# A change to a kernel

A Trainium2 kernel in raw Bass. Each change is traced through the code before it is run; then its result is given, and at the end why.

## The inputs

From the reference program:

~~~python
kernel_name = 'mk_gnn_preln_d1_gnn_r8_7d2c9c'
~~~

The reference program's inputs, by name, type and shape:

~~~text
x: float32 [6250, 128]
src: int32 [100000]
dst: int32 [100000]
edge_type_8: int32 [100000]
node_type_8: int32 [6250]
L0_gnn_Wk: float32 [2, 8, 128, 128]
L0_gnn_Wq: float32 [2, 8, 128, 128]
L0_gnn_Wv: float32 [2, 8, 128, 128]
L0_gnn_Wa: float32 [2, 8, 128, 128]
L0_gnn_pri: float32 [2, 8, 8]
L0_gnn_Watt: float32 [2, 8, 8, 16, 16]
L0_gnn_Wmsg: float32 [2, 8, 8, 16, 16]
L0_gnn_skip: float32 [2, 8]
L0_gnn_ln_g: float32 [2, 128]
L0_gnn_ln_b: float32 [2, 128]
L0_gnn_Wff: float32 [128, 128]
L0_gnn_bff: float32 [128]
~~~

## The kernel

This version passes the check below. Parts that the changes do not touch are left out, as marked.

~~~python
import concourse.bass as bass
from concourse import mybir
from contextlib import ExitStack
F32 = mybir.dt.float32
BF16 = mybir.dt.bfloat16
I32 = mybir.dt.int32
ALU = mybir.AluOpType
ACT = mybir.ActivationFunctionType
AX = mybir.AxisListType
P = 128
N = 6250
E = 100000
D = 128
H = 8
HS = D // H
TN = 8
R = 8
L = 2
NT = 50
NP = NT * P
TT = N // P + TN
AWAY = 1e6
G = 14
GH = G * H
B = 56
U = 4
T = B * G
# ... lines 28 to 32 left out
BIG = 1e30
# ... lines 34 to 50 left out
    c["ident"] = sb("ident", [P, P])
    c["row"] = sb("row_iota", [P, P])
    c["before"] = sb("before", [P, P])
    c["ones"] = sb("ones", [P, P])
    c["tile_mask"] = sb("tile_mask", [GH, G])
    c["head_of_row"] = sb("head_of_row", [GH, H])
    c["head_of_feature"] = sb("head_of_feature", [H, D])
# ... lines 58 to 60 left out
    made, copied = sem("constants_made"), sem("constants_copied")
# ... lines 62 to 89 left out
            g.affine_select(out=c["tile_mask"][:, :], in_=one[0:GH, 0:G], compare_op=ALU.is_ge, fill=0.0,
                            base=0, pattern=[[-H, G]], channel_multiplier=1).then_inc(made, 1)
# ... lines 92 to 94 left out
            g.affine_select(out=c["tile_mask"][:, :], in_=c["tile_mask"][:, :], compare_op=ALU.is_ge,
                            fill=0.0, base=H - 1, pattern=[[H, G]], channel_multiplier=-1).then_inc(made, 1)
# ... lines 97 to 105 left out
            nc.vector.tensor_reduce(c["head_of_row"][:, :],
                                    c["ident"][0:GH, 0:GH].rearrange("p (g h) -> p h g", h=H),
                                    axis=AX.X, op=ALU.add).then_inc(copied, 1)
# ... lines 109 to 115 left out
        sb = lambda n, s, d=F32: st.enter_context(nc.sbuf_tensor(n, s, d))
# ... lines 117 to 119 left out
        ps = st.enter_context(nc.psum_tensor("l_ps", [1, 1], F32))
# ... lines 121 to 160 left out
        sb = lambda n, sh, d=F32: st.enter_context(nc.sbuf_tensor(f"s_{n}", sh, d))
        dst, key = sb("dst", [P, T], I32), sb("key", [P, T], I32)
        dstf, number = sb("dstf", [P, T]), sb("number", [P, T])
        after, diag, same = sb("after", [P, P]), sb("diag", [P, P]), sb("same", [P, P])
        zero, count, run = sb("zero", [P, NT]), sb("count", [P, NT]), sb("run", [P, NT])
        col, rank, total, held, place = (sb(n, [P, 1]) for n in ("col", "rank", "total", "held", "place"))
        idx, key_c, to, to1 = (sb(n, [P, 1], I32) for n in ("idx", "key_c", "to", "to1"))
        ps = st.enter_context(nc.psum_tensor("s_ps", [P, P], F32))
# ... lines 169 to 193 left out
                    def then(ins, wait=True):
                        k[0] += 1
                        ins.then_inc(s["dv"], 1)
                        if wait:
                            dve.wait_ge(s["dv"], at + k[0])
# ... lines 199 to 202 left out
                    then(v.tensor_tensor(after[:, :], c["ones"][:, :], c["before"][:, :], ALU.subtract))
                    then(v.tensor_tensor(after[:, :], after[:, :], c["ident"][:, :], ALU.subtract))
# ... lines 205 to 211 left out
                        then(v.tensor_scalar(diag[:, :], c["ident"][:, :], col[:, 0:1], None, ALU.mult))
# ... lines 213 to 243 left out
                        nc.tensor.matmul(ps[:, :], c["ones"][:, :], diag[:, :], start=True, stop=True).then_inc(s["pe"], 1)
                    pe.wait_ge(s["dv"], 4 + T * C1 + 1)
                    nc.tensor.matmul(ps1[:, :], c["before"][:, :], run[:, NT - 1:NT], start=True, stop=True).then_inc(s["pe"], 1)
# ... lines 247 to 280 left out
def edge_tables(nc, c, sem, x, ntype, edge_dst, edge_key, tab, scratch):
    s = Signals(sem, "tables")
    with ExitStack() as st:
        sb = lambda n, sh, d=F32: st.enter_context(nc.sbuf_tensor(n, sh, d))
# ... lines 285 to 304 left out
        ends_, size, tiles_, upto, shift_ = (sb(f"e_{n}", [P, TN]) for n in ("ends", "size", "tiles", "upto", "shift"))
# ... lines 306 to 311 left out
        ps_before, ps_all = (st.enter_context(nc.psum_tensor(f"e_ps_{n}", [P, 512], F32)) for n in ("before", "all"))
# ... lines 313 to 317 left out
        with nc.Block() as block:
# ... lines 319 to 355 left out
            def _(dve):
                v = nc.vector
                n = [0]
                def did(ins):
                    ins.then_inc(s["dv"], 1)
                    n[0] += 1
                def then(ins):
                    did(ins)
                    dve.wait_ge(s["dv"], n[0])
# ... lines 365 to 392 left out
                    def then(ins):
                        k[0] += 1
                        ins.then_inc(s["order"], 1)
                        dve.wait_ge(s["order"], k[0])
# ... lines 397 to 415 left out
                    then(v.tensor_tensor(order["at"][:, :, :], order["run"][:, :, :], order["all"][:, :, :], ALU.subtract))
                    then(v.tensor_tensor(order["at"][:, :, :], order["at"][:, :, :], per_kind(shift_), ALU.add))
                    then(v.tensor_tensor(flat(order["at"]), flat(order["at"]), ps_before[:, 0:TN * NT], ALU.add))
                    then(v.tensor_tensor(order["at"][:, :, :], order["at"][:, :, :], one_of[:, :, :], ALU.mult))
# ... lines 420 to 458 left out
                did(v.tensor_copy(xr[:, :, D], num[:, :]))
                v.tensor_tensor(xr[:, :, D + 1], cf[:, :], pre[:, :], ALU.add).then_inc(s["slot"], 1)
                by_kind()
                dve.wait_ge(s["lrb_in"], 16 * G)
# ... lines 463 to 468 stand in the diff
                pe.wait_ge(s["dv"], 7)
                t.matmul(ps_s[0:Q, 0:1], c["before"][0:Q, 0:Q], cid[:, W - 1:W], start=True, stop=True).then_inc(s["pe"], 1)
# ... lines 471 to 541 left out
def node_stage(nc, c, s, own, spent, l, tab, scratch, acc, weights, out):
    first, last = l == 0, l == L
    KV, NQ, AG = 3, 3, 4
    ABOUT = 4
    GROUPS = -(-NT // ABOUT)
    HALF_R = R * 2 * HS
    LOADS = 7
    TL = TT // LOADS
    kv_put, q_put, ag_in = own["kv_put"], own["q_put"], own["ag_in"]
    def count(signals, at, times):
        turns = len(signals)
        before = l if signals is not ag_in else l - 1
# ... lines 554 to 560 stand in the diff
        wide = pb("wide", [P, 4, 512])
        ps_ag, ps_lin, ps_turn, ps_out = (pb(n, [P, 512]) for n in ("ps_ag", "ps_lin", "ps_turn", "ps_out"))
# ... lines 563 to 570 left out
        if not first:
# ... lines 572 to 579 stand in the diff
            wa_all = sb("wa_all", [P, TN, D])
# ... lines 581 to 597 left out
        def tiles(of, n):
# ... lines 599 to 605 stand in the diff
                def load(to, of, sm):
                    sp.dma_start(to, of).then_inc(sm, 16)
                if first:
                    for n in range(LOADS):
                        load(xr[:, n * TL:(n + 1) * TL, :], tiles(scratch["rows"], n), rows_in[n])
                if not first:
# ... lines 612 to 619 stand in the diff
                        sp.wait_ge(s["norm"], n + 1)
                        load(scratch["h"][n * P:(n + 1) * P, :], norm[n % NQ][:, :], h_out[n % NQ])
# ... lines 622 to 626 left out
            def _(dve):
                v = nc.vector
                regs = {n: [dve.alloc_register(f"dve_{n}{l}_{k}") for k in range(4)] for n in ("kind", "kind_a")}
# ... lines 630 to 649 stand in the diff
                    dve.wait_ge(s["by_type"], 1)
# ... lines 651 to 654 left out
                if not last:
                    dve.wait_ge(c["relations_in"], 16 * 3 * H * L)
# ... lines 657 to 782 left out
            def _(act):
                a = nc.scalar
                def load(to, of, sm):
                    a.dma_start(to, of).then_inc(sm, 16)
# ... lines 787 to 801 left out
                if not first:
                    for n in range(1, LOADS):
                        load(h[:, n * TL:(n + 1) * TL, :], tiles(scratch["h"], n), rows_in[n])
# ... lines 805 to 810 stand in the diff
                    act.wait_ge(s["ag_ps"], i + 1)
                    if i >= 2:
                        act.wait_ge(s["lin"], i - 1)
                    a.activation(ag_t[i % 2][:, :], ps_ag[:, 0:P], ACT.Copy).then_inc(s["ag_t"], 1)
# ... lines 815 to 819 left out
                def root(k):
                    four = slice(4 * k, 4 * k + 4)
# ... lines 822 to 829 left out
                def rows_turned(i):
# ... lines 831 to 833 left out
                    if first:
                        ins = a.activation(ht[i % 2][:, :], ps_turn[:, 0:P], ACT.Copy)
# ... lines 836 to 871 left out
            @block.tensor
            def _(pe):
# ... lines 874 to 885 stand in the diff
                    if i >= 1:
                        pe.wait_ge(s["ag_t"], i)
                    t.transpose(ps_ag[:, 0:P], ag[i % AG][:, :], c["ident"][:, :]).then_inc(s["ag_ps"], 1)
# ... lines 889 to 909 left out
                def relate(i):
                    pe.wait_ge(s["kv_t"], i + 1)
# ... lines 912 to 918 stand in the diff
                    for k in range(2):
                        for q in range(4):
                            at = slice(q * 32, (q + 1) * 32)
                            ins = t.matmul(wide[:, q, k * HALF_R:(k + 1) * HALF_R], kv_t[i % 2][at, k, :],
                                           bd[k][at, :, :].rearrange("p r f -> p (r f)"), start=True, stop=True)
                    ins.then_inc(s["rel"], 1)
# ... lines 925 to 945 left out
            def _(pool):
                g = nc.gpsimd
                at = lambda ap, i: bass.IndirectOffsetOnAxis(ap=ap[:, i:i + 1], axis=0)
# ... lines 949 to 956 stand in the diff
                                         bounds_check=NP - 1, oob_is_err=False).then_inc(ag_in[i % AG], 16)
                def put_q(i):
# ... lines 959 to 961 left out
                    g.indirect_dma_start(out=scratch["q"][:, :], out_offset=at(tab["slot"], i), in_=q_sb[i % NQ][:, :], in_offset=None,
                                         bounds_check=NP - 1, oob_is_err=False).then_inc(q_put[i % NQ], 16)
# ... lines 964 to 991 left out
                        pool.wait_ge(kv_put[u], count(kv_put, u, len(range(u, TT, KV))))
# ... lines 993 to 999 stand in the diff
    AHEAD = 2 * U
    fours = [range(FOUR * k, min(G, FOUR * (k + 1))) for k in range(NF)]
    with ExitStack() as st:
        sb = lambda n, sh, d=F32: st.enter_context(nc.sbuf_tensor(f"g{l}_{n}", sh, d))
        pb = lambda n, sh: st.enter_context(nc.psum_tensor(f"g{l}_{n}", sh, F32))
        ids = [sb(f"ids{u}", [P, U * G], I32) for u in range(2)]
        rows = [sb(f"rows{j}", [P, G, 2 * D]) for j in range(U)]
        qw = [sb(f"qw{u}", [P, G, D]) for u in range(2)]
        rank_row = [sb(f"rank_row{u}", [P, G * P], BF16) for u in range(2)]
# ... lines 1009 to 1027 stand in the diff
            with engine.Fori(1, count // U) as i:
                for j in range(U):
                    body(i, j, i * U + j)
# ... lines 1031 to 1047 stand in the diff
                regs = [sp.alloc_register(f"sp_window{l}_{k}") for k in range(4)]
                rank_d = scratch["rank16"].rearrange("(b o w) -> b o w", o=1, w=G * P)
                def ranks(b, u):
                    sp.dma_start(rank_row[u][:, :], rank_d[bass.ds(b, 1), :, :].rearrange("b o w -> (b o) w").to_broadcast([P, G * P])).then_inc(ranks_in[u], 16)
# ... lines 1052 to 1063 left out
                sp.wait_ge(ranks_in[0], (B // 2 + 1) * 16)
            @block.gpsimd
            def _(pool):
                g_ = nc.gpsimd
                def number(first, u):
                    g_.tensor_copy(ids[u][:, :], tab["key"][:, bass.ds(first * G, U * G)]).then_inc(s["ids"], 1)
# ... lines 1070 to 1076 stand in the diff
                        if g == 0 and j == 0:
                            pool.wait_ge(s["ids"], turn + 1)
                            pool.sem_inc(s["go"], 1)
                        g_.indirect_dma_start(out=rows[j][:, g, :], out_offset=None, in_=scratch["kv"][:, :],
                                              in_offset=bass.IndirectOffsetOnAxis(ap=ids[half][:, j * G + g:j * G + g + 1], axis=0)).then_inc(rows_in[2 * j + (g >= EARLY)], 16)
                def eight(first, turn):
                    for n in range(AHEAD):
                        batch(first + n, n % U, n // U, turn + n // U)
                number(0, 0)
# ... lines 1086 to 1095 stand in the diff
                        dve.wait_ge(s["spread"], (b - 1) * NF)
# ... lines 1097 to 1271 stand in the diff
                def sums(b, j, k):
                    if k == 0:
# ... lines 1274 to 1284 stand in the diff
                        pe.wait_ge(s["turned"], b * NF + k - 1)
                    for n, g in enumerate(fours[k]):
                        ins = t.transpose(ps_hot[k % 2][:, n, :], hot_t[j % 2][:, g, :], c["ident"][:, :])
                    ins.then_inc(s["turned_ps"], 1)
                def spread(i, j, b, k):
                    if k == 0:
                        pe.wait_ge(q_in[j % 2], (i * 2 + j // 2 + 1) * 16 * G)
                        pe.wait_ge(s["hot_t"], b + 1)
                    if not (early(b, 1) and k < 2):
                        pe.wait_ge(s["prod"], b * NF + k - 1)
                    for n, g in enumerate(fours[k]):
                        ins = t.matmul(ps_q[k % 2][:, n, :], hot_t[j % 2][:, g, :], qw[j % 2][:, g, :], start=True, stop=True)
# ... lines 1297 to 1348 stand in the diff
                   Wff=Wff, bff=bff)
    dram = lambda n, sh, d=F32: nc.dram_tensor(n, sh, d, kind="Internal").ap()
# ... lines 1351 to 1354 left out
    with ExitStack() as st:
        sb = lambda n, s, d=F32: st.enter_context(nc.sbuf_tensor(n, s, d))
        sem = lambda n: st.enter_context(nc.semaphore(n))
        c = constants(nc, sb, sem, weights)
        tab = dict(key=sb("edge_key_sb", [P, T + U * G], I32), tile_type=sb("tile_type", [1, TT], I32),
# ... lines 1360 to 1371 stand in the diff
        for l in range(L):
            node_stage(nc, c, nodes, put, edges, l, tab, scratch, acc, weights, out)
            edge_stage(nc, c, edges, own(f"edges{l}_rows_in", 2 * U), nodes, l, tab, scratch, acc)
# ... lines 1375 to 1391 left out
~~~

## The check

Each version is built for the chip and then run in the instruction-level simulator with its race detector on. The run must end, and the outputs must be finite and agree with the reference within bounds. A version can fail by a data race, a semaphore race, a deadlock, NaN or inf, wrong values, a read of memory that it has not written, or a refusal by the build. The simulator fills memory that was never written with NaN and refuses most reads of bytes that still belong to an earlier tile.

## Change 1, to the kernel above

~~~diff
--- before.py
+++ after.py
@@ -463,6 +463,9 @@
                 then(v.memset(tab["seam"][:, :, :], 0.0))
                 then(v.tensor_tensor(tab["seam"][:, :, 1:P], lrb[:, :, 1:P], lrb[:, :, 0:P - 1], ALU.subtract))
                 did(v.tensor_scalar(tab["seam"][:, :, 1:P], tab["seam"][:, :, 1:P], -BIG, None, ALU.mult))
+                dve.wait_ge(s["rows_in"], 48)
+                then(v.tensor_scalar(tab["through"][:, :], tab["pass"][:, :], 0.0, None, ALU.is_equal))
+                did(v.tensor_scalar(tab["apart"][:, :], tab["through"][:, :], -1.0, 1.0, ALU.mult, ALU.add))
             @block.tensor
             def _(pe):
                 t = nc.tensor
@@ -554,7 +557,7 @@
         return 16 * (before * len(range(at % turns, TT, turns)) + times)
     rows_in = [s[f"rows_in{n}"] for n in range(LOADS)]
     h_out = [s[f"h_out{u}"] for u in range(NQ)]
-    a_out = [s[f"a_out{u}"] for u in range(2)]
+    a_out = [s[f"a_out{u}"] for u in range(4)]
     with ExitStack() as st:
         sb = lambda n, sh, d=F32: st.enter_context(nc.sbuf_tensor(f"n{l}_{n}", sh, d))
         pb = lambda n, sh: st.enter_context(nc.psum_tensor(f"n{l}_{n}", sh, F32))
@@ -572,8 +575,7 @@
             h = sb("h", [P, TT, D])
             skip, al, by_type = sb("skip", [P, TN]), sb("al", [P, TT]), sb("by_type", [P, TT, TN])
             gain, shift = sb("gain", [P, 1]), sb("shift", [P, 1])
-            recip = [sb(f"recip{u}", [P, ABOUT, H]) for u in range(2)]
-            agg = [sb(f"agg{u}", [P, ABOUT, D]) for u in range(2)]
+            agg = [sb(f"agg{u}", [P, ABOUT, D]) for u in range(4)]
             ag = [sb(f"ag{u}", [P, D]) for u in range(AG)]
             ag_t = [sb(f"ag_t{u}", [P, P]) for u in range(2)]
             act_out = [sb(f"act_out{u}", [P, D]) for u in range(2)]
@@ -599,7 +601,7 @@
             return of[n * TL * P:(n + 1) * TL * P, :].rearrange("(t p) d -> p t d", p=P)
         def pairs(out_):
             return out_[:, 0:2 * P].rearrange("p (a n) -> p a n", a=2)
-        with nc.Block() as block:
+        with nc.Block(no_gpsimd_drain=True) as block:
             @block.sync
             def _(sp):
                 spent.clear(sp)
@@ -612,8 +614,8 @@
                     a_d = scratch["agg"].rearrange("(t p) d -> p t d", p=P)
                     for k in range(GROUPS):
                         n = min(ABOUT, NT - k * ABOUT)
-                        sp.wait_ge(s["agg"], k + 1)
-                        load(a_d[:, k * ABOUT:k * ABOUT + n, :], agg[k % 2][:, 0:n, :], a_out[k % 2])
+                        sp.wait_ge(s["agg_a" if k % 2 else "agg_v"], k // 2 + 1)
+                        load(a_d[:, k * ABOUT:k * ABOUT + n, :], agg[k % 4][:, 0:n, :], a_out[k % 4])
                 def step(i):
                     if real(i + 2) and not last:
                         n = i + 2
@@ -630,20 +632,12 @@
                 if not first:
                     for u in range(AG):
                         v.memset(ag[u][:, :], 0.0).then_inc(s["blank"], 1)
-                    for k in range(GROUPS):
-                        u, n = k % 2, min(ABOUT, NT - k * ABOUT)
+                    for k in range(0, GROUPS, 2):
+                        n = min(ABOUT, NT - k * ABOUT)
                         dve.wait_ge(s["sums_t"], k + 1)
-                        v.tensor_scalar(recip[u][:, 0:n, :], wide[:, 2 + u, :].rearrange("p (g h d) -> p g h d", g=ABOUT, h=H)[:, 0:n, :, 0], 1e-16, None,
-                                        ALU.add).then_inc(s["den"], 1)
-                        dve.wait_ge(s["den"], k + 1)
-                        v.reciprocal(recip[u][:, 0:n, :], recip[u][:, 0:n, :]).then_inc(s["recip"], 1)
-                        if k >= 2:
-                            dve.wait_ge(a_out[u], 16 * (k // 2))
-                        dve.wait_ge(s["recip"], k + 1)
-                        v.tensor_tensor(agg[u][:, 0:n, :].rearrange("p g (h d) -> p g h d", h=H),
-                                        wide[:, u, :].rearrange("p (g h d) -> p g h d", g=ABOUT, h=H)[:, 0:n, :, :],
-                                        recip[u][:, 0:n, :].rearrange("p g (h o) -> p g h o", o=1).to_broadcast([P, n, H, HS]),
-                                        ALU.mult).then_inc(s["agg"], 1)
+                        if k >= 4:
+                            dve.wait_ge(a_out[k % 4], 16 * (k // 4))
+                        v.tensor_copy(agg[k % 4][:, 0:n, :].rearrange("p g d -> p (g d)"), wide[:, k % 4, 0:n * D]).then_inc(s["agg_v"], 1)
                     dve.wait_ge(s["gates"], 1)
                     v.tensor_tensor(by_type[:, :, :], tab["type"][:, :, :],
                                     skip[:, :].rearrange("p (o t) -> p o t", o=1).to_broadcast([P, TT, TN]), ALU.mult).then_inc(s["by_type"], 1)
@@ -805,6 +799,12 @@
                 if last:
                     load(xr[:, :, :], scratch["rows"].rearrange("(t p) d -> p t d", p=P), s["xr"])
                 if not first:
+                    for k in range(1, GROUPS, 2):
+                        n = min(ABOUT, NT - k * ABOUT)
+                        act.wait_ge(s["sums_t"], k + 1)
+                        if k >= 4:
+                            act.wait_ge(a_out[k % 4], 16 * (k // 4))
+                        a.activation(agg[k % 4][:, 0:n, :].rearrange("p g d -> p (g d)"), wide[:, k % 4, 0:n * D], ACT.Copy).then_inc(s["agg_a"], 1)
                     act.wait_ge(s["w_small"], 16 * (7 if last else 3))
                     a.activation(skip[:, :], skip[:, :], ACT.Sigmoid).then_inc(s["gates"], 1)
                 def sums_turned(i):
@@ -874,12 +874,11 @@
                 t = nc.tensor
                 if not first:
                     for k in range(GROUPS):
-                        if k >= 2:
-                            pe.wait_ge(s["agg"], k - 1)
+                        if k >= 4:
+                            pe.wait_ge(s["agg_a" if k % 2 else "agg_v"], k // 2 - 1)
                         for g in range(min(ABOUT, NT - k * ABOUT)):
                             at = (k * ABOUT + g) * P
-                            t.transpose(wide[:, k % 2, g * P:(g + 1) * P], acc[:, 0, at:at + P], c["ident"][:, :])
-                            ins = t.transpose(wide[:, 2 + k % 2, g * P:(g + 1) * P], acc[:, 1, at:at + P], c["ident"][:, :])
+                            ins = t.transpose(wide[:, k % 4, g * P:(g + 1) * P], acc[:, at:at + P], c["ident"][:, :])
                         ins.then_inc(s["sums_t"], 1)
                 def turn_sums(i):
                     pe.wait_ge(ag_in[i % AG], count(ag_in, i, i // AG + 1))
@@ -912,7 +911,8 @@
                     if i == 0:
                         pe.wait_ge(s["built"], 1)
                         if not first:
-                            pe.wait_ge(s["agg"], GROUPS)
+                            pe.wait_ge(s["agg_v"], -(-GROUPS // 2))
+                            pe.wait_ge(s["agg_a"], GROUPS // 2)
                     else:
                         pe.wait_ge(s["kv_a"], 2 * i)
                         pe.wait_ge(s["kv_v"], 2 * i)
@@ -949,8 +949,8 @@
                 def gather(i):
                     if i == 0:
                         pool.wait_ge(s["blank"], AG)
-                        for u in range(2):
-                            pool.wait_ge(a_out[u], 16 * len(range(u, GROUPS, 2)))
+                        for u in range(4):
+                            pool.wait_ge(a_out[u], 16 * len(range(u, GROUPS, 4)))
                     if i >= AG:
                         pool.wait_ge(s["ag_ps"], i - AG + 1)
                     g.indirect_dma_start(out=ag[i % AG][:, :], out_offset=None, in_=scratch["agg"][:, :], in_offset=at(tab["slot"], i),
@@ -993,7 +993,6 @@
 def edge_stage(nc, c, s, rows_in, spent, l, tab, scratch, acc):
     q_in = [s[f"q_in{u}"] for u in range(2)]
     ranks_in = [s[f"ranks_in{u}"] for u in range(2)]
-    TP = G // 2
     EARLY = 8
     FOUR = 4
     NF = -(-G // FOUR)
@@ -1009,19 +1008,23 @@
         hot_t = [sb(f"hot_t{u}", [P, G, P]) for u in range(2)]
         hot = [sb(f"hot{j}", [P, G, P]) for j in range(U)]
         score = sb("score", [P, G, H])
-        fwd, top, m, shifted, exp_t = (sb(n, [GH, P]) for n in ("fwd", "top", "m", "shifted", "exp_t"))
-        ends = sb("ends", [GH, 2, G])
-        carry = [sb(f"carry{u}", [H, G + 1]) for u in range(2)]
-        into, top1, delta, grown = (sb(n, [H, G]) for n in ("into", "top1", "delta", "grown"))
-        into_x = sb("into_x", [H, G, H])
+        fwd, top, shifted, exp_t, upto, total, alpha = (sb(n, [GH, P]) for n in ("fwd", "top", "shifted", "exp_t", "upto", "total", "alpha"))
+        ends = sb("ends", [GH, 4, G])
+        tops, sums_of = sb("tops", [H, T + 1]), sb("sums_of", [H, T + 1])
+        before, joint, coeff, add = (sb(n, [H, G]) for n in ("before", "joint", "coeff", "add"))
+        below, grown, part, share = (sb(n, [H, 2, G]) for n in ("below", "grown", "part", "share"))
+        whole = sb("whole", [H, G])
         seam = sb("seam", [GH, P + 1], BF16)
-        scale = [sb(f"scale{u}", [P, G]) for u in range(2)]
+        same = sb("same", [GH, P + 1], BF16)
+        scale = [sb(f"scale{u}", [P, 2, G]) for u in range(2)]
+        gained = [sb(f"gained{u}", [P, 1]) for u in range(2)]
         ps_q = [pb(f"ps_q{u}", [P, FOUR, D]) for u in range(2)]
         ps_hot = [pb(f"ps_hot{u}", [P, FOUR, P]) for u in range(2)]
-        ps_sum = [pb(f"ps_sum{u}", [P, 2, 2, P]) for u in range(2)]
-        for_dve, for_act = pb("ps_dve", [P, 512]), pb("ps_act", [P, 512])
-        score_t, ends_ps, into_ps = for_dve[0:GH, 0:P], for_dve[0:H, 128:128 + 2 * G], for_dve[0:GH, 160:161]
-        exp_ps, scale_ps = for_act[:, 0:GH], for_act[:, 128:128 + G]
+        ps_sum = [pb(f"ps_sum{u}", [P, FOUR, P]) for u in range(2)]
+        ps_a, ps_b = pb("ps_a", [P, 512]), pb("ps_b", [P, 512])
+        score_t, ends_ps = ps_a[0:GH, 0:P], ps_a[0:H, P:P + 4 * G]
+        alpha_ps, scale_ps = ps_b[:, 0:GH], ps_b[:, P:P + 2 * G]
+        first_top, last_top, first_sum, last_sum = (ends_ps[:, n * G:(n + 1) * G] for n in range(4))
         def over(engine, body, after, count=B):
             for j in range(U):
                 body(0, j, j)
@@ -1031,17 +1034,15 @@
             if after:
                 after()
         def in_flight(i, j, b):
-            whole = isinstance(b, int)
-            return tuple(None if whole and not 0 <= b - n < B else (b - n, (j - n) % U) for n in range(3))
+            whole_ = isinstance(b, int)
+            return tuple(None if whole_ and not 0 <= b - n < B else (b - n, (j - n) % U) for n in range(3))
         def early(b, n):
             return isinstance(b, int) and b < n
         def windows(engine, regs, b, g):
             if g % 4 == 0:
                 engine.reg_load(regs, tab["w0"][0:1, bass.ds(b * NB + g, 4)])
             return engine.snap(regs[g % 4], min_val=0, max_val=N)
-        def pair(k):
-            return range(2 * k, 2 * k + 2)
-        with nc.Block() as block:
+        with nc.Block(no_gpsimd_drain=True) as block:
             @block.sync
             def _(sp):
                 spent.clear(sp)
@@ -1070,7 +1071,7 @@
                 def batch(b, j, half, turn):
                     for g in range(G):
                         if g % FOUR == 0 and not early(b, U):
-                            pool.wait_ge(s["sums"], (b - U) * TP + min(TP, g // 2 + 2))
+                            pool.wait_ge(s["sums"], (b - U) * NF + g // FOUR + 1)
                             pool.sem_inc(s["go"], 1)
                         if g == EARLY and j == U - 1:
                             number(b + 1, 1 - half)
@@ -1086,10 +1087,10 @@
                 eight(0, 0)
                 with pool.Fori(1, B // AHEAD) as i:
                     eight(i * AHEAD, i * 2)
+                pool.wait_ge(s["ids"], B // U + 1)
             @block.vector
             def _(dve):
                 v = nc.vector
-                regs = [dve.alloc_register(f"dve_window{l}_{k}") for k in range(4)]
                 def one_hot(b, u, turn):
                     dve.wait_ge(ranks_in[u], turn * 16)
                     if not early(b, 2):
@@ -1097,175 +1098,176 @@
                         dve.wait_ge(s["turned_ps"], (b - 1) * NF)
                     v.tensor_scalar(hot_t[u][:, :, :].rearrange("p g e -> p (g e)"), rank_row[u][:, :], c["number"][:, 0:1], None,
                                     ALU.is_equal).then_inc(s["hot_t"], 1)
-                def columns(b, j, k):
-                    at_node = [windows(dve, regs, b, g) for g in pair(k)]
-                    dve.wait_ge(s["copied"], b * G + 2 * k + 2)
-                    for g, w in zip(pair(k), at_node):
-                        if not (early(b, 1) and g == 0):
-                            dve.wait_ge(s["column"], b * G + g)
-                        at = acc[:, :, bass.ds(w, 1)]
-                        v.scalar_tensor_tensor(out=at, in0=at, scalar=scale[j % 2][:, g:g + 1], in1=ps_sum[(j * TP + k) % 2][:, g % 2, :, 0:1],
-                                               op0=ALU.mult, op1=ALU.add).then_inc(s["column"], 1)
                 def products(i, j, b, k):
                     four = fours[k]
                     if k == 0:
                         dve.wait_ge(rows_in[2 * j], (i + 1) * 16 * EARLY)
                     if k * FOUR == EARLY:
                         dve.wait_ge(rows_in[2 * j + 1], (i + 1) * 16 * (G - EARLY))
-                    part = rows[j][:, four[0]:four[-1] + 1, 0:D]
+                    half = rows[j][:, four[0]:four[-1] + 1, 0:D]
                     dve.wait_ge(s["spread"], b * NF + k + 1)
-                    v.tensor_tensor(part, part, ps_q[k % 2][:, 0:len(four), :], ALU.mult).then_inc(s["prod"], 1)
+                    v.tensor_tensor(half, half, ps_q[k % 2][:, 0:len(four), :], ALU.mult).then_inc(s["prod"], 1)
                 def scores(j, b):
                     dve.wait_ge(s["prod"], b * NF + NF)
                     v.reduce_sum(score[:, :, :], rows[j][:, :, 0:D].rearrange("p g (h d) -> p g h d", h=H),
                                  axis=AX.X).then_inc(s["score"], 1)
+                def of_tiles(a):
+                    return c["tile_mask"][:, :].rearrange("p (o g) -> p o g", o=1).to_broadcast([GH, 2, G]), \
+                        a[:, 0:P:P - 1].rearrange("p (a o) -> p a o", o=1).to_broadcast([GH, 2, G])
                 def own_maxima(b):
                     dve.wait_ge(s["score_t"], b + 1)
-                    dve.wait_ge(s["seam"], b + 1)
+                    dve.wait_ge(s["flags"], 2 * b + 2)
                     v.tensor_tensor_scan(fwd[:, :], seam[:, 0:P], score_t, -BIG, ALU.add, ALU.max).then_inc(s["chain"], 1)
                     dve.wait_ge(s["chain"], b * CHAIN + 1)
                     v.tensor_tensor_scan(top[:, ::-1], seam[:, 1:P + 1][:, ::-1], fwd[:, ::-1], -BIG, ALU.add, ALU.max).then_inc(s["chain"], 1)
                     dve.wait_ge(s["chain"], b * CHAIN + 2)
-                    v.tensor_tensor(ends[:, :, :], c["tile_mask"][:, :].rearrange("p (o g) -> p o g", o=1).to_broadcast([GH, 2, G]),
-                                    top[:, 0:P:P - 1].rearrange("p (a o) -> p a o", o=1).to_broadcast([GH, 2, G]),
-                                    ALU.mult).then_inc(s["ends"], 1)
-                def carried(b, j):
+                    v.tensor_tensor(shifted[:, :], score_t, top[:, :], ALU.subtract).then_inc(s["shifted"], 1)
+                    mask, two = of_tiles(top)
+                    v.tensor_tensor(ends[:, 0:2, :], mask, two, ALU.mult).then_inc(s["ends"], 1)
+                def own_shares(b):
+                    dve.wait_ge(s["exp_t"], b + 1)
+                    v.tensor_tensor_scan(upto[:, :], same[:, 0:P], exp_t[:, :], 0.0, ALU.mult, ALU.add).then_inc(s["chain"], 1)
+                    dve.wait_ge(s["chain"], b * CHAIN + 3)
+                    v.tensor_tensor_scan(total[:, ::-1], seam[:, 1:P + 1][:, ::-1], upto[:, ::-1], -BIG, ALU.add, ALU.max).then_inc(s["chain"], 1)
+                    dve.wait_ge(s["chain"], b * CHAIN + 4)
+                    mask, two = of_tiles(total)
+                    v.tensor_tensor(ends[:, 2:4, :], mask, two, ALU.mult).then_inc(s["ends"], 1)
+                    v.reciprocal(total[:, :], total[:, :]).then_inc(s["chain"], 1)
+                    dve.wait_ge(s["chain"], b * CHAIN + 5)
+                    v.tensor_tensor(alpha[:, :], exp_t[:, :], total[:, :], ALU.mult).then_inc(s["alpha"], 1)
+                def joined_tops(b):
                     dve.wait_ge(s["ends_ps"], b + 1)
-                    ca, cb = carry[j % 2], carry[1 - j % 2]
-                    v.tensor_copy(ca[:, 0:1], cb[:, G:G + 1]).then_inc(s["chain"], 1)
-                    v.tensor_tensor_scan(ca[:, 1:G + 1], tab["pass"][:, bass.ds(b * G, G)], ends_ps[:, G:2 * G],
-                                         cb[:, G:G + 1], ALU.add, ALU.max).then_inc(s["chain"], 1)
-                    dve.wait_ge(s["chain"], b * CHAIN + 4)
-                    v.tensor_tensor(into[:, :], ca[:, 0:G], tab["new"][:, bass.ds(b * G, G)], ALU.add).then_inc(s["chain"], 1)
-                    dve.wait_ge(s["chain"], b * CHAIN + 5)
-                    v.tensor_tensor(top1[:, :], into[:, :], ends_ps[:, 0:G], ALU.max).then_inc(s["chain"], 1)
-                    v.tensor_tensor(into_x[:, :, :], into[:, :].rearrange("p (g o) -> p g o", o=1).to_broadcast([H, G, H]),
-                                    c["ident"][0:H, 0:H].rearrange("p (o h) -> p o h", o=1).to_broadcast([H, G, H]),
-                                    ALU.mult).then_inc(s["carry"], 1)
+                    v.tensor_tensor_scan(tops[:, bass.ds(b * G + 1, G)], tab["pass"][:, bass.ds(b * G, G)], last_top,
+                                         tops[:, bass.ds(b * G, 1)], ALU.add, ALU.max).then_inc(s["chain"], 1)
                     dve.wait_ge(s["chain"], b * CHAIN + 6)
-                    v.tensor_tensor(delta[:, :], into[:, :], top1[:, :], ALU.subtract).then_inc(s["scale"], 1)
-                def shift(b):
-                    dve.wait_ge(s["carry_ps"], b + 1)
-                    v.tensor_tensor_scan(m[:, :], seam[:, 0:P], top[:, :], into_ps, ALU.add, ALU.max).then_inc(s["chain"], 1)
+                    v.tensor_tensor(before[:, :], tops[:, bass.ds(b * G, G)], tab["new"][:, bass.ds(b * G, G)], ALU.add).then_inc(s["chain"], 1)
                     dve.wait_ge(s["chain"], b * CHAIN + 7)
-                    v.tensor_tensor(shifted[:, :], score_t, m[:, :], ALU.subtract).then_inc(s["shifted"], 1)
+                    v.tensor_tensor(joint[:, :], before[:, :], first_top, ALU.max).then_inc(s["chain"], 1)
+                    dve.wait_ge(s["chain"], b * CHAIN + 8)
+                    v.tensor_tensor(below[:, 1, :], first_top, joint[:, :], ALU.subtract).then_inc(s["below"], 1)
+                    v.tensor_tensor(below[:, 0, :], before[:, :], joint[:, :], ALU.subtract).then_inc(s["below"], 1)
+                def joined_sums(b):
+                    dve.wait_ge(s["grown"], b + 1)
+                    v.tensor_tensor(coeff[:, :], grown[:, 0, :], tab["through"][:, bass.ds(b * G, G)], ALU.mult).then_inc(s["chain"], 1)
+                    v.tensor_tensor(add[:, :], grown[:, 1, :], tab["apart"][:, bass.ds(b * G, G)], ALU.max).then_inc(s["chain"], 1)
+                    v.tensor_tensor(part[:, 1, :], grown[:, 1, :], first_sum, ALU.mult).then_inc(s["chain"], 1)
+                    dve.wait_ge(s["chain"], b * CHAIN + 10)
+                    v.tensor_tensor(add[:, :], add[:, :], last_sum, ALU.mult).then_inc(s["chain"], 1)
+                    dve.wait_ge(s["chain"], b * CHAIN + 12)
+                    v.tensor_tensor_scan(sums_of[:, bass.ds(b * G + 1, G)], coeff[:, :], add[:, :], sums_of[:, bass.ds(b * G, 1)],
+                                         ALU.mult, ALU.add).then_inc(s["chain"], 1)
+                    dve.wait_ge(s["chain"], b * CHAIN + 13)
+                    v.tensor_tensor(part[:, 0, :], grown[:, 0, :], sums_of[:, bass.ds(b * G, G)], ALU.mult).then_inc(s["chain"], 1)
+                    dve.wait_ge(s["chain"], b * CHAIN + 14)
+                    v.tensor_tensor(whole[:, :], part[:, 0, :], part[:, 1, :], ALU.add).then_inc(s["chain"], 1)
+                    dve.wait_ge(s["chain"], b * CHAIN + 15)
+                    v.reciprocal(whole[:, :], whole[:, :]).then_inc(s["chain"], 1)
+                    dve.wait_ge(s["chain"], b * CHAIN + 16)
+                    v.tensor_tensor(share[:, :, :], part[:, :, :], whole[:, :].rearrange("p (o g) -> p o g", o=1).to_broadcast([H, 2, G]),
+                                    ALU.mult).then_inc(s["share"], 1)
                 def messages(b, j):
-                    dve.wait_ge(s["exp_sb"], b + 1)
-                    part = rows[j][:, :, D:2 * D].rearrange("p g (h d) -> p g h d", h=H)
-                    v.tensor_tensor(part, part, exp_ps.rearrange("p (g h o) -> p g h o", h=H, o=1).to_broadcast([P, G, H, HS]),
+                    dve.wait_ge(s["alpha_ps"], b + 1)
+                    half = rows[j][:, :, D:2 * D].rearrange("p g (h d) -> p g h d", h=H)
+                    v.tensor_tensor(half, half, alpha_ps.rearrange("p (g h o) -> p g h o", h=H, o=1).to_broadcast([P, G, H, HS]),
                                     ALU.mult).then_inc(s["message"], 1)
                 def step(i, j, b):
                     new, mid, old = in_flight(i, j, b)
+                    if new:
+                        products(i, j, b, 0)
                     if mid:
                         own_maxima(mid[0])
-                    if old:
-                        columns(*old, 0)
-                    if new:
-                        products(i, j, b, 0)
-                    if mid:
-                        carried(*mid)
-                    if old:
-                        columns(*old, 1)
+                    if new:
+                        products(i, j, b, 1)
                     if new and in_flight(i, j + 1, b + 1)[0]:
                         one_hot(b + 1, (j + 1) % 2, i * 2 + (j + 1) // 2 + 1)
                     if mid:
-                        shift(mid[0])
-                    if old:
-                        columns(*old, 2)
-                    if new:
-                        products(i, j, b, 1)
-                    if old:
-                        columns(*old, 3)
+                        own_shares(mid[0])
                     if new:
                         products(i, j, b, 2)
-                    if old:
-                        columns(*old, 4)
+                    if mid:
+                        joined_tops(mid[0])
                     if new:
                         products(i, j, b, 3)
-                    if old:
-                        columns(*old, 5)
-                    if new:
-                        scores(j, b)
                     if mid:
                         messages(*mid)
-                    if old:
-                        columns(*old, 6)
-                v.memset(acc[:, 0, :], 0.0).then_inc(s["zeroed"], 1)
-                v.memset(acc[:, 1, :], 0.0).then_inc(s["zeroed"], 1)
-                for u in range(2):
-                    v.memset(carry[u][:, :], -BIG).then_inc(s["zeroed"], 1)
+                        joined_sums(mid[0])
+                    if new:
+                        scores(j, b)
+                v.memset(acc[:, :], 0.0).then_inc(s["zeroed"], 1)
+                v.memset(tops[:, 0:1], -BIG).then_inc(s["zeroed"], 1)
+                v.memset(sums_of[:, 0:1], 0.0).then_inc(s["zeroed"], 1)
                 one_hot(0, 0, 1)
-                dve.wait_ge(s["zeroed"], 4)
+                dve.wait_ge(s["zeroed"], 3)
                 def end():
-                    for n in range(U + 2):
+                    for n in range(U + 1):
                         step(B // U - 1, n, B - U + n)
                 over(dve, step, end, B - U)
-                dve.wait_ge(s["column"], T)
             @block.scalar
             def _(act):
                 a = nc.scalar
                 regs = [act.alloc_register(f"act_window{l}_{k}") for k in range(4)]
-                def copies(b, j, k):
-                    for g in pair(k):
+                def means(b, j, k, tiles):
+                    for g in tiles:
                         w = windows(act, regs, b, g)
-                        if g % 2 == 0:
-                            act.wait_ge(s["sums"], b * TP + k + 1)
+                        if g % FOUR == 0:
+                            act.wait_ge(s["sums"], b * NF + k + 1)
                         if early(b, 1) and g == 0:
-                            act.wait_ge(s["zeroed"], 4)
-                        else:
+                            act.wait_ge(s["zeroed"], 3)
+                        if not (early(b, 1) and g < 2):
+                            act.wait_ge(s["joined"], b * G + g - 1)
+                        a.activation(gained[g % 2][:, :], ps_sum[k % 2][:, g % FOUR, 0:1], ACT.Copy,
+                                     scale=scale[j % 2][:, 1, g:g + 1]).then_inc(s["gained"], 1)
+                        if not (early(b, 1) and g == 0):
                             act.wait_ge(s["copied"], b * G + g)
-                        a.activation(acc[:, :, bass.ds(w + 1, P - 1)], ps_sum[(j * TP + k) % 2][:, g % 2, :, 1:P],
-                                     ACT.Copy).then_inc(s["copied"], 1)
+                        a.activation(acc[:, bass.ds(w + 1, P - 1)], ps_sum[k % 2][:, g % FOUR, 1:P], ACT.Copy).then_inc(s["copied"], 1)
+                        act.wait_ge(s["gained"], b * G + g + 1)
+                        if not (early(b, 1) and g == 0):
+                            act.wait_ge(s["joined"], b * G + g)
+                        at = acc[:, bass.ds(w, 1)]
+                        a.activation(at, at, ACT.Identity, scale=scale[j % 2][:, 0, g:g + 1], bias=gained[g % 2][:, :]).then_inc(s["joined"], 1)
                 def turned(b, j, k):
                     four = fours[k]
                     act.wait_ge(s["turned_ps"], b * NF + k + 1)
                     a.activation(hot[j][:, four[0]:four[-1] + 1, :], ps_hot[k % 2][:, 0:len(four), :], ACT.Copy).then_inc(s["turned"], 1)
                 def flags(b):
                     if not early(b, 1):
-                        act.wait_ge(s["chain"], b * CHAIN)
-                    a.activation(seam[:, :], tab["seam"][:, bass.ds(b, 1), :].rearrange("p o e -> p (o e)"),
-                                 ACT.Copy).then_inc(s["seam"], 1)
+                        act.wait_ge(s["alpha"], b)
+                    of_batch = tab["seam"][:, bass.ds(b, 1), :].rearrange("p o e -> p (o e)")
+                    a.activation(seam[:, :], of_batch, ACT.Copy).then_inc(s["flags"], 1)
+                    a.activation(same[:, :], of_batch, ACT.Relu, bias=c["ones"][0:GH, 0:1]).then_inc(s["flags"], 1)
                 def step(i, j, b):
                     new, mid, old = in_flight(i, j, b)
+                    if mid:
+                        act.wait_ge(s["shifted"], mid[0] + 1)
+                        a.activation(exp_t[:, :], shifted[:, :], ACT.Exp).then_inc(s["exp_t"], 1)
                     if old:
-                        copies(*old, 0)
+                        means(*old, 0, fours[0])
                     if new:
                         turned(b, j, 0)
                     if old:
-                        copies(*old, 1)
+                        means(*old, 1, fours[1])
                     if mid:
-                        act.wait_ge(s["scale"], mid[0] + 1)
-                        a.activation(grown[:, :], delta[:, :], ACT.Exp).then_inc(s["scale_sb"], 1)
+                        act.wait_ge(s["below"], 2 * mid[0] + 2)
+                        a.activation(grown[:, :, :], below[:, :, :], ACT.Exp).then_inc(s["grown"], 1)
+                    if new:
+                        turned(b, j, 1)
                     if old:
-                        copies(*old, 2)
+                        means(*old, 2, fours[2])
+                    if new:
+                        turned(b, j, 2)
                     if mid:
                         act.wait_ge(s["scale_ps"], mid[0] + 1)
-                        a.activation(scale[mid[1] % 2][:, :], scale_ps, ACT.Copy).then_inc(s["scale_sb"], 1)
-                        act.wait_ge(s["shifted"], mid[0] + 1)
-                        a.activation(exp_t[:, :], shifted[:, :], ACT.Exp).then_inc(s["exp_t"], 1)
-                    if new:
-                        turned(b, j, 1)
+                        a.activation(scale[mid[1] % 2][:, :, :], scale_ps.rearrange("p (a g) -> p a g", a=2), ACT.Copy).then_inc(s["scale_sb"], 1)
                     if old:
-                        copies(*old, 3)
-                    if mid:
-                        act.wait_ge(s["exp_ps"], mid[0] + 1)
-                        a.activation(rows[mid[1]][:, :, 0:D].rearrange("p g (h d) -> p g h d", h=H),
-                                     exp_ps.rearrange("p (g h o) -> p g h o", h=H, o=1).to_broadcast([P, G, H, HS]), ACT.Copy).then_inc(s["exp_sb"], 1)
-                    if old:
-                        copies(*old, 4)
-                    if new:
-                        turned(b, j, 2)
+                        means(*old, 3, fours[3])
+                    if new:
                         turned(b, j, 3)
-                    if old:
-                        copies(*old, 5)
-                    if new:
                         flags(b)
-                    if old:
-                        copies(*old, 6)
                 def end():
                     for n in range(2):
                         step(B // U, n, B + n)
                 over(act, step, end)
+                act.wait_ge(s["joined"], T)
             @block.tensor
             def _(pe):
                 t = nc.tensor
@@ -1274,11 +1276,9 @@
                         pe.wait_ge(s["message"], b + 1)
                         pe.wait_ge(s["turned"], (b + 1) * NF)
                     if not (early(b, 1) and k < 2):
-                        pe.wait_ge(s["column"], b * G + 2 * k - 2)
-                    ps = ps_sum[(j * TP + k) % 2]
-                    for g in pair(k):
-                        t.matmul(ps[:, g % 2, 0, :], rows[j][:, g, D:2 * D], hot[j][:, g, :], start=True, stop=True)
-                        ins = t.matmul(ps[:, g % 2, 1, :], rows[j][:, g, 0:D], hot[j][:, g, :], start=True, stop=True)
+                        pe.wait_ge(s["joined"], b * G + fours[k - 2][-1] + 1 if k >= 2 else (b - 1) * G + fours[k + 2][-1] + 1)
+                    for g in fours[k]:
+                        ins = t.matmul(ps_sum[k % 2][:, g % FOUR, :], rows[j][:, g, D:2 * D], hot[j][:, g, :], start=True, stop=True)
                     ins.then_inc(s["sums"], 1)
                 def turn(b, j, k):
                     if not (early(b, 1) and k < 2):
@@ -1297,52 +1297,44 @@
                     ins.then_inc(s["spread"], 1)
                 def step(i, j, b):
                     new, mid, old = in_flight(i, j, b)
+                    if new:
+                        spread(i, j, b, 0)
+                        spread(i, j, b, 1)
                     if mid:
                         pe.wait_ge(s["score"], mid[0] + 1)
                         t.transpose(score_t, score[:, :, :].rearrange("p g h -> p (g h)"), c["ident"][:, :]).then_inc(s["score_t"], 1)
-                    if new:
-                        spread(i, j, b, 0)
                     if old:
                         sums(*old, 0)
                     if new:
                         turn(b, j, 0)
-                    if mid:
-                        pe.wait_ge(s["ends"], mid[0] + 1)
-                        t.matmul(ends_ps, c["head_of_row"][:, :], ends[:, :, :].rearrange("p a g -> p (a g)"), start=True, stop=True).then_inc(s["ends_ps"], 1)
+                        spread(i, j, b, 2)
                     if old:
                         sums(*old, 1)
                     if new:
-                        spread(i, j, b, 1)
+                        turn(b, j, 1)
                     if mid:
-                        pe.wait_ge(s["carry"], mid[0] + 1)
-                        t.matmul(into_ps, into_x[:, :, :].rearrange("p g h -> p (g h)"), c["ones"][0:H, 0:1], start=True, stop=True).then_inc(s["carry_ps"], 1)
-                        pe.wait_ge(s["scale_sb"], mid[0] * 2 + 1)
-                        t.matmul(scale_ps, c["head_of_feature"][:, :], grown[:, :], start=True, stop=True).then_inc(s["scale_ps"], 1)
+                        pe.wait_ge(s["ends"], 2 * mid[0] + 2)
+                        t.matmul(ends_ps, c["head_of_row"][:, :], ends[:, :, :].rearrange("p a g -> p (a g)"), start=True, stop=True).then_inc(s["ends_ps"], 1)
+                        pe.wait_ge(s["alpha"], mid[0] + 1)
+                        t.transpose(alpha_ps, alpha[:, :], c["ident"][0:GH, 0:GH]).then_inc(s["alpha_ps"], 1)
+                    if new:
+                        spread(i, j, b, 3)
                     if old:
                         sums(*old, 2)
                     if new:
-                        turn(b, j, 1)
-                        spread(i, j, b, 2)
+                        turn(b, j, 2)
                     if old:
                         sums(*old, 3)
+                    if new:
+                        turn(b, j, 3)
                     if mid:
-                        pe.wait_ge(s["exp_t"], mid[0] + 1)
-                        t.transpose(exp_ps, exp_t[:, :], c["ident"][0:GH, 0:GH]).then_inc(s["exp_ps"], 1)
-                    if new:
-                        turn(b, j, 2)
-                        spread(i, j, b, 3)
-                    if old:
-                        sums(*old, 4)
-                    if new:
-                        turn(b, j, 3)
-                    if old:
-                        sums(*old, 5)
-                        sums(*old, 6)
+                        pe.wait_ge(s["share"], mid[0] + 1)
+                        t.matmul(scale_ps, c["head_of_feature"][:, :], share[:, :, :].rearrange("p a g -> p (a g)"), start=True, stop=True).then_inc(s["scale_ps"], 1)
                 def end():
                     for n in range(2):
                         step(B // U, n, B + n)
                 over(pe, step, end)
-CHAIN = 7
+CHAIN = 16
 def gnn(nc: bass.Bass, x, src, dst, edge_type_8, node_type_8, Wk, Wq, Wv, Wa, pri, Watt, Wmsg, skip, ln_g, ln_b,
         Wff, bff, out):
     weights = dict(Wk=Wk, Wq=Wq, Wv=Wv, Wa=Wa, pri=pri, Watt=Watt, Wmsg=Wmsg, skip=skip, ln_g=ln_g, ln_b=ln_b,
@@ -1360,12 +1352,12 @@
                    seam=sb("seam_flags", [GH, B, P + 1], BF16),
                    w0=sb("window_starts_sb", [1, B * NB], I32), new=sb("tile_new_sb", [H, T], BF16),
                    id=sb("node_id", [P, TT], I32), slot=sb("node_slot", [P, TT], I32), type=sb("node_type", [P, TT, TN]))
-        tab["pass"] = sb("tile_pass_sb", [H, T], BF16)
+        tab["pass"], tab["through"], tab["apart"] = (sb(f"tile_{n}_sb", [H, T], BF16) for n in ("pass", "through", "apart"))
         unsorted = sb("unsorted", [1, 1], I32)
         edge_lists(nc, sem, dst, src, edge_type_8, edge_dst, edge_key, unsorted)
         edge_sort(nc, c, sem, edge_dst, edge_key, unsorted, dram("dst_slots", [NP, 1]))
         edge_tables(nc, c, sem, x, node_type_8, edge_dst, edge_key, tab, scratch)
-        acc = sb("acc", [P, 2, NP])
+        acc = sb("acc", [P, NP])
         own = lambda name, count: [sem(f"{name}{k}") for k in range(count)]
         put = dict(kv_put=own("nodes_kv_put", 3), q_put=own("nodes_q_put", 3), ag_in=own("nodes_ag_in", 4))
         nodes, edges = Signals(sem, "nodes"), Signals(sem, "edges")
~~~

### Trace

1. Hunks in order.
- Tables: DVE adds a wait on `rows_in` at 48 and writes `tab["through"]` and `tab["apart"]`.
- Node: `a_out` and `agg` go from 2 to 4 buffers and `recip` goes. `agg` splits into `agg_v` (DVE, even k) and `agg_a` (ACT, odd k) over four `wide` banks. `Block(no_gpsimd_drain=True)` appears.
- Edge buffers: `tops`, `sums_of`, `same`, `gained`, `scale [P,2,G]`; one-bank `ps_sum` pair, `ps_a`, `ps_b`.
- Edge engines: pool waits in fours plus a final `ids` wait. DVE normalises within a tile. ACT joins columns of `acc`. PE has one sums matmul per tile.
- `CHAIN` 16; `acc` becomes `[P, NP]`.

2. Tables. `through` is 1 where pass is 0, and `apart` = 1 - through. Both are bf16 in SBUF, and the first is waited through `then`. PE's `wait_ge(s["dv"], 7)` is not lowered, since the increments come at the end of the DVE list. The `rows_in` DMAs stand in lines left out, so whether 48 is their exact total is not shown.

3. Node groups: GROUPS = 13, so DVE has k=0,2..12 (7) and ACT 1..11 (6). PE at k=4 waits `agg_v` 1 (k=0), at k=5 `agg_a` 1, at k=12 `agg_v` 5 (k=8): the last user of bank k%4 each time. SP waits k//2+1. Buffer k=4 waits `a_out[0]` 16, k=12 waits 48. Pool waits 64,48,48,48, which are the 4,3,3,3 stores. `relate(0)` waits 7 and 6. The last group is n=2, and 0:256 is read and was written. No bank is shared while in use.

4. Does dropping the Pool drain leave work loose? In edge, `number` runs once plus once per four batches: 1+14 = 15 = `B // U + 1`. Every gather is met by `rows_in` in `products`. In node, the visible `kv_put` wait covers its stores; the rest of that tail is left out.

5. PSUM in edge: `ps_q` 2, `ps_hot` 2, `ps_sum` 2 (4*128*4 = 2048 bytes each), `ps_a`, `ps_b`: 8 banks. `ends_ps` is columns 128..183 and `scale_ps` 128..155.

6. CHAIN count per batch: maxima 1,2; shares 3,4, reciprocal 5; tops 6, before 7, joint 8; coeff 9, add 10, part 11, add 12, sums 13, part 14, whole 15, reciprocal 16. This is exactly 16. The wait at +10 has 11 outstanding. Could 11 arrive before 10? All three are on VectorE, whose queue the Trainium skill (PSUM page) calls strict FIFO, so the tenth is `add`. Each read after write in the chain has its wait, including `part` and `whole` before `share`.

7. Bank `ps_a`: could PE write `ends_ps` while DVE reads `score_t`? PE waits `ends` 2b+2. The second `ends` follows `exp_t`, which ACT made after waiting on `shifted`, the last reader of `score_t`. The next `score_t` waits on `score`, issued after `joined_sums` has read the sums. That closes it.

8. Bank `ps_b`: `scale_ps` waits `share`, behind `messages` on DVE. Does `alpha_ps` of batch 1 (PE step 2) collide with ACT's copy of `scale_ps` of batch 0 (ACT step 1)? No `joined` wait exists yet for sums k<2. But `turn(2, j, 1)` just before waits `turned` 8, which is `turned(1,..,3)`, issued on ACT after that copy. In the tail, where there is no turn, `sums` k=1 waits `joined` to the end of the previous batch, also after the copy. Ordered.

9. ACT now reads `scale` as an operand on the engine that wrote it, with no wait on `scale_sb`. The Trainium skill (VectorE page) warns that a ScalarE accumulator output used as the next op's scale is stale without a semaphore, so an ordering is needed. For batch 0: the copy at step 1, then `flags(1)`; at step 2 ACT waits `shifted` 2, and DVE got there through `flags` 4. FIFO puts the copy before `flags(1)`, so it has finished. For batch 55 there is no `mid` at step 57, but g=0 waits `joined` 55*14-1 = 769, which counts tile 12 of batch 54, issued after the copy. Closed.

10. `means`, tile 0: `gained` 1, `copied` 1, then `joined` after `gained` 1. Tile 1 waits `copied` 1 and `joined` 1. Tile 2 waits `joined` 1 before reusing `gained[0]`; G is even, so parity continues over batches. The column at `w` was written by an earlier copy (`copied` waited) or an earlier join (`joined` waited). Copies write from w+1, so they miss the column joined in the same tile. With w at most 6250, column 6377 is below 6400. `acc` is zeroed under `zeroed` 3, matching three memsets.

11. `ps_sum` reuse: k=2 waits b*14+4, k=3 b*14+8, next k=0 waits (b-1)*14+12, k=1 waits (b-1)*14+14. These are the last tiles held in that bank. Pool waits `(b-4)*4 + g//4 + 1` before rewriting rows of that four. NF = 4, so the counts agree.

12. Is there a cycle? Steady step b: PE issues `spread` 0,1, then `score_t`. DVE makes `products` 0, maxima; ACT exp. PE `sums` 0, `turn` 0, `spread` 2, `sums` 1, `turn` 1, all needing only ACT's previous step or `products` 0. DVE shares give `ends` and `alpha`; PE then gives `ends_ps`, `alpha_ps`, `spread` 3. `sums` 2 needs `means` of four 0, `sums` 3 four 1: ACT reaches both. `grown` needs `joined_tops`, after `spread` 2. `turn` 3 needs `turned` 1, right after `grown`. `scale_ps` needs `share`, which needs `grown`; ACT takes `scale_ps` after `turned` 2. `flags(b)` needs `alpha` b, made this step. DVE ends at step 56 with mid only, where ACT and PE go to 57 for `old`. No cycle.

13. Buffer reuse across engines: `ends` is rewritten after `ends_ps` was waited, `alpha` after `alpha_ps`, `below` after `grown`. `share` of the next batch follows its `grown`, which ACT issues after having waited the previous `scale_ps`. `seam` and `same` are rewritten after `alpha`, later than both scans that read them.

14. Arithmetic. `same` = Relu(seam+1): 1 inside a run, 0 at a start; position 0 gives 1 with initial 0. `total` is the run maximum of `upto`, at least exp(0)=1, so the reciprocal is finite. For a new node `before` is near -1e30, `grown` row 0 is 0, shares are 0 and 1. One of the two `grown` values is 1 and sums are positive, so `whole` is not 0. For `through` = 0 the next sum is max(grown,1)*last_sum = last_sum; for 1 it is rescaled old plus new. A node without edges stays 0, as num/(den+1e-16) gave.

15. Legality: every DVE pair has at most one PSUM operand (such as `last_top`, `first_sum`, `score_t`, `alpha_ps`), and starts are all partition 0. ACT takes [P,1] pointers for scale and bias, which the ScalarE page allows. GpSimd touches no PSUM. Space: `acc` frees 25600 bytes per partition; `tops` and `sums_of` add 6280, `through` and `apart` 3136, and `agg` 4096.

16. Forecast: a pass. The riskiest access is ACT's read of `scale`, closed for batch 0 by `dve.wait_ge(s["flags"], 2 * b + 2)` under ACT's `shifted` wait. What remains open is the unseen `rows_in` total, the node pool tail and the builder's treatment of Copy with a pointer scale.

Verdict before the run: it passes the check (chance of passing: 83 in 100).

### Result

The version failed with a data race.

~~~text
RaceCondition: Single-core race (core 0)
WRITE(g0_total) without proper synchronization with prior op READ(g0_total) which is DVE instruction #494, but this WRITE is only synchronized with DVE instructions through #493.
Prior Instruction I-6841 : DVE TensorTensor wait:S[edges_chain]>=4 out=[dt.float32@g0_ends_set+28:[[56, 112], [1, 28]]] in=[dt.float32@tile_mask_set:[[14, 112], [0, 2], [1, 14]], dt.float32@g0_total_set:[[128, 112], [127, 2], [0, 14]]] op=AluOpType.mult  update:S[edges_ends]++1
Current Instruction I-6842 : DVE Reciprocal out=[dt.float32@g0_total_set:[[128, 112], [1, 128]]] in=[dt.float32@g0_total_set:[[128, 112], [1, 128]]]  update:S[edges_chain]++1
~~~

## Trying a fix

The message names two neighbouring DVE instructions in `own_shares`. I-6841, #494, is the `ends[:, 2:4, :]` product: it reads `total` and increments `edges_ends`. I-6842 is the in-place `v.reciprocal(total[:, :], total[:, :])`, which the change added. The last wait before both is `chain` at `b * CHAIN + 4`, which counts the scan that wrote `total`, hence synchronization only through #493. The queue alone does not prove that the product has finished reading. The product increments `ends`, not `chain`, so this repair waits there. `own_maxima` gives one increment per batch and this product the second, so its count is `2 * b + 2`. Waiting there keeps `CHAIN` at 16. The other in-place writes, of `add` and `whole`, already have waits at +10 and +15.

~~~diff
--- before.py
+++ after.py
@@ -1133,4 +1133,5 @@
                     mask, two = of_tiles(total)
                     v.tensor_tensor(ends[:, 2:4, :], mask, two, ALU.mult).then_inc(s["ends"], 1)
+                    dve.wait_ge(s["ends"], 2 * b + 2)
                     v.reciprocal(total[:, :], total[:, :]).then_inc(s["chain"], 1)
                     dve.wait_ge(s["chain"], b * CHAIN + 5)
~~~

The wait holds the reciprocal until the product has read `total`. Both counted increments come from DVE instructions already issued, so no cycle forms, and the next batch's increments come after the wait. No count or buffer changes. The printed rewrites of `top`, `part`, `gained` and `scale` recount as ordered. The first race may hide a later one, a wrong value or a fault in the unprinted tails, so some risk remains. Chance of passing: 85 in 100.

The patched version passed the check.

The run confirms that the added wait on `ends` is enough for the check; the patched version was not run on a chip. It cures the reported fault and keeps the whole change. By the printed waits, a separate output buffer for the reciprocal, read by `alpha`, should also do. "The other in-place writes, of `add` and `whole`" is incomplete: both `half` products on DVE and ACT's `a.activation(at, at, ...)` also write in place.

## Why change 1 failed

The message decides the rule: the race detector counts two consecutive DVE instructions as unordered without a wait, for a write after a read too. A wait on the producer of a buffer orders its readers after that producer, but says nothing of when those readers have finished.

Before the change the edge stage had no `total`; the `total` of the sort is another buffer. The removed in-place `v.reciprocal(recip[u]...` came directly after a wait on `den`, and `recip` had no other reader between its producer and that write.

On a chip the result is unclear. The Trainium skill calls VectorE a strict FIFO and reports stale same-engine reads after writes, but measures no write after read. Not run.

The trace in hindsight. Step 6 stopped short: what it states holds, but it is incomplete. It closed with "Each read after write in the chain has its wait" and checked only that direction. Its list goes from "shares 3,4" to "reciprocal 5" and omits the `ends` multiply between them.

Step 13 asked about reuse only "across engines", and no step tested the in-place reciprocal against its neighbour, although both lines were printed. Its "both scans" is also a miscount: three scans read `seam` and one reads `same`, all of them before `alpha`.

Step 12 says that `sums` 0 and its neighbours need "only ACT's previous step or `products` 0". That is false: `sums` 0 also waits on `message`, from DVE's previous step. This closes no cycle.

The FIFO claim in step 6 concerns the order in which chain increments arrive; the race detector does not take it to order this write after that read. The other counts recheck: `CHAIN` 16, `ids` 15, `joined` 769. The patched version carries the items step 16 left open and passes; step 16 forecast a pass without this pair among them.

To carry over. When a change adds a write over a buffer, in place or not, list every earlier reader of that buffer on the same engine, including those that increment another semaphore, and find the wait or explicit drain covering each; a wait on the buffer's producer does not cover the readers issued after that producer.
